# A change to a kernel

A Trainium2 kernel in Tile for eight cores. Each change is traced through the code before it is run; then its result is given, and at the end why.

## The inputs

From the reference program:

~~~python
kernel_name = 'mk_xattn_seq_d2_seqx_r4_e73dd4'
~~~

The reference program's inputs, by name, type and shape, before any split over the cores:

~~~text
x: bfloat16 [64, 128, 320]
ctx_768: bfloat16 [64, 128, 192]
L0_xattn_Wq: bfloat16 [320, 320]
L0_xattn_Wk: bfloat16 [192, 320]
L0_xattn_Wv: bfloat16 [192, 320]
L0_xattn_Wq_ca: bfloat16 [4, 320]
L0_xattn_Wk_ca: bfloat16 [192, 320]
L0_xattn_Wv_ca: bfloat16 [192, 320]
L0_xattn_Wout: bfloat16 [320, 320]
L0_xattn_b_out: bfloat16 [320]
L1_xattn_n1_g: bfloat16 [320]
L1_xattn_n1_b: bfloat16 [320]
L1_xattn_q1: bfloat16 [320, 320]
L1_xattn_k1: bfloat16 [320, 320]
L1_xattn_v1: bfloat16 [320, 320]
L1_xattn_o1_w: bfloat16 [320, 320]
L1_xattn_o1_b: bfloat16 [320]
L1_xattn_n2_g: bfloat16 [320]
L1_xattn_n2_b: bfloat16 [320]
L1_xattn_q2: bfloat16 [320, 320]
L1_xattn_k2: bfloat16 [192, 320]
L1_xattn_v2: bfloat16 [192, 320]
L1_xattn_o2_w: bfloat16 [320, 320]
L1_xattn_o2_b: bfloat16 [320]
L1_xattn_n3_g: bfloat16 [320]
L1_xattn_n3_b: bfloat16 [320]
L1_xattn_ff_w1: bfloat16 [320, 2560]
L1_xattn_ff_b1: bfloat16 [2560]
L1_xattn_ff_w2: bfloat16 [1280, 320]
L1_xattn_ff_b2: bfloat16 [320]
~~~

## The kernel

This version passes the check below.

~~~python
import concourse.bass as bass
import concourse.tile as tile
from concourse import mybir
from contextlib import ExitStack
F32 = mybir.dt.float32
BF = mybir.dt.bfloat16
AF = mybir.ActivationFunctionType
OP = mybir.AluOpType
AX = mybir.AxisListType
NB = 8
D = 320
DP = 384
C = 192
CP = 256
K3 = (0, 1, 2)
K2 = (0, 1)
SC0 = 40.0 ** -0.5
SC1 = 16.0 ** -0.5
RLO = 1e-30
RHI = 1e30
def input_shard_spec():
    ax = ("core_a", "core_b", "hbm")
    return {"x": (ax, None, None), "ctx_768": (ax, None, None)}
def kernel(tc: tile.TileContext, ins: dict, outs: list) -> None:
    nc = tc.nc
    out = outs[0]
    ins = {k: v[tuple(slice(None) for _ in v.shape)] for k, v in ins.items()}
    es = ExitStack()
    with es:
        cp = es.enter_context(tc.tile_pool(name="const", bufs=1))
        wp = es.enter_context(tc.tile_pool(name="work", bufs=2))
        att = ExitStack()
        ap_ = att.enter_context(tc.tile_pool(name="attc", bufs=1))
        ps = es.enter_context(tc.psum_pool(name="ps", bufs=1))
        def mm_ps(shape, dt=F32, name="mm"):
            return ps.tile(shape, dt, name=name, tag="mm", bufs=4)
        def ev(eng, o, i):
            if eng == "v":
                nc.vector.tensor_copy(out=o, in_=i)
            elif eng == "s":
                nc.scalar.copy(out=o, in_=i)
            else:
                nc.gpsimd.tensor_copy(out=o, in_=i)
        xg, cg = [], []
        for g in range(2):
            xg.append(ap_.tile([128, 4, DP], BF, name=f"x_in{g}"))
            cg.append(ap_.tile([128, 4, CP], BF, name=f"c_in{g}"))
        def load_act(g):
            nc.sync.dma_start(out=cg[g][:, :, 0:C], in_=ins["ctx_768"][4 * g : 4 * g + 4].rearrange("b s d -> s b d"))
            nc.scalar.dma_start(out=xg[g][:, :, 0:D], in_=ins["x"][4 * g : 4 * g + 4].rearrange("b s d -> s b d"))
        def alloc_w(name, rows, cols, pad=0, pool=None):
            return (pool or ap_).tile([128, (rows + 127) // 128, cols + pad], BF, name="w_" + name)
        def load_w(t, name, rows, cols, e0, e1):
            full = rows // 128
            src = ins[name]
            e0.dma_start(out=t[:, 0:full, 0:cols], in_=src[0 : full * 128, :].rearrange("(c p) n -> p c n", p=128))
            rem = rows - full * 128
            if rem:
                e1.dma_start(out=t[0:rem, full, 0:cols], in_=src[full * 128 : rows, :])
        wq = wp.tile([128, 3, DP], BF, name="w_wq", tag="bq")
        wk = wp.tile([128, 2, D], BF, name="w_wk", tag="bk")
        wv = alloc_w("wv", C, D)
        wqca = ap_.tile([4, DP], BF, name="wqca")
        wkca = alloc_w("wkca", C, D, 64)
        wvca = alloc_w("wvca", C, D, 64)
        wout = alloc_w("wout", D, D)
        q1 = alloc_w("q1", D, D, 64)
        k1 = alloc_w("k1", D, D, 64)
        v1 = alloc_w("v1", D, D)
        o1 = alloc_w("o1", D, D)
        q2 = alloc_w("q2", D, D, 64)
        k2 = alloc_w("k2", C, D, 64)
        v2 = alloc_w("v2", C, D)
        o2 = alloc_w("o2", D, D)
        w1 = alloc_w("w1", D, 2560, pool=cp)
        w2 = alloc_w("w2", 1280, D, pool=cp)
        vecs = cp.tile([6, DP], BF, name="vecs")
        b2bc = cp.tile([128, D], BF, name="b2bc")
        ident = cp.tile([128, 128], BF, name="ident")
        nc.gpsimd.memset(ident[:], 1.0)
        nc.gpsimd.affine_select(out=ident[:], in_=ident[:], pattern=[[-1, 128]], compare_op=OP.is_equal,
                                fill=0.0, base=0, channel_multiplier=1)
        nc.vector.memset(cg[0][:, :, C:CP], 0.0)
        nc.vector.memset(xg[0][:, :, D:DP], 0.0)
        nc.vector.memset(wk[64:128, 1, :], 0.0)
        nc.vector.memset(wq[64:128, 2, :], 0.0)
        nc.vector.memset(wqca[:, D:DP], 0.0)
        nc.vector.memset(cg[1][:, :, C:CP], 0.0)
        nc.vector.memset(xg[1][:, :, D:DP], 0.0)
        for t in (wv, wkca, wvca, k2, v2):
            nc.vector.memset(t[64:128, 1, :], 0.0)
        nc.vector.memset(wq[:, :, D:DP], 0.0)
        for t in (wkca, wvca):
            nc.vector.memset(t[:, :, D:DP], 0.0)
        for t in (wout, q1, k1, v1, o1, q2, o2, w1):
            nc.vector.memset(t[64:128, 2, :], 0.0)
        nc.vector.memset(vecs[:, D:DP], 0.0)
        load_act(0)
        load_w(wk, "L0_xattn_Wk", C, D, nc.sync, nc.sync)
        load_w(wq, "L0_xattn_Wq", D, D, nc.scalar, nc.scalar)
        nc.scalar.dma_start(out=wqca[:, 0:D], in_=ins["L0_xattn_Wq_ca"])
        load_w(wv, "L0_xattn_Wv", C, D, nc.sync, nc.sync)
        load_act(1)
        load_w(wkca, "L0_xattn_Wk_ca", C, D, nc.sync, nc.sync)
        load_w(wvca, "L0_xattn_Wv_ca", C, D, nc.sync, nc.sync)
        load_w(wout, "L0_xattn_Wout", D, D, nc.sync, nc.sync)
        load_w(q1, "L1_xattn_q1", D, D, nc.sync, nc.sync)
        load_w(k1, "L1_xattn_k1", D, D, nc.sync, nc.sync)
        load_w(v1, "L1_xattn_v1", D, D, nc.sync, nc.sync)
        load_w(o1, "L1_xattn_o1_w", D, D, nc.sync, nc.sync)
        load_w(k2, "L1_xattn_k2", C, D, nc.sync, nc.sync)
        load_w(v2, "L1_xattn_v2", C, D, nc.sync, nc.sync)
        load_w(q2, "L1_xattn_q2", D, D, nc.sync, nc.sync)
        load_w(o2, "L1_xattn_o2_w", D, D, nc.sync, nc.sync)
        load_w(w1, "L1_xattn_ff_w1", D, 2560, nc.sync, nc.sync)
        load_w(w2, "L1_xattn_ff_w2", 1280, D, nc.sync, nc.sync)
        def load_small():
            nc.gpsimd.dma_start(out=wout[64:65, 2, 0:D], in_=ins["L0_xattn_b_out"].unsqueeze(0))
            for i, n in enumerate(["n1_g", "n1_b", "n2_g", "n2_b", "n3_g", "n3_b"]):
                nc.gpsimd.dma_start(out=vecs[i : i + 1, 0:D], in_=ins["L1_xattn_" + n].unsqueeze(0))
            nc.gpsimd.dma_start(out=o1[64:65, 2, 0:D], in_=ins["L1_xattn_o1_b"].unsqueeze(0))
            nc.gpsimd.dma_start(out=o2[64:65, 2, 0:D], in_=ins["L1_xattn_o2_b"].unsqueeze(0))
            nc.gpsimd.dma_start(out=w1[64:65, 2, :], in_=ins["L1_xattn_ff_b1"].unsqueeze(0))
            nc.gpsimd.dma_start(out=b2bc[:], in_=ins["L1_xattn_ff_b2"].unsqueeze(0).to_broadcast([128, D]))
        neghalf = cp.tile([128, 4], F32, name="neghalf")
        nc.vector.memset(neghalf[:], -0.5)
        sel4 = ap_.tile([128, 4], BF, name="sel4")
        nc.gpsimd.memset(sel4[:], 1.0)
        nc.gpsimd.affine_select(out=sel4[:], in_=sel4[:], pattern=[[-1, 4]], compare_op=OP.is_equal,
                                fill=0.0, base=-124, channel_multiplier=1)
        rsel = ap_.tile([128, 4, 4, 8, 4], BF, name="rsel")
        nc.vector.memset(rsel[:], 0.0)
        for b in range(4):
            nc.vector.tensor_copy(out=rsel[:, b, b], in_=sel4[:].unsqueeze(1).to_broadcast([128, 8, 4]))
        hmask = ap_.tile([128, 8], F32, name="hmask")
        hm4 = ap_.tile([128, 8, 4], F32, name="hm4")
        nc.gpsimd.memset(hm4[:], 1.0)
        nc.gpsimd.affine_select(out=hm4[:], in_=hm4[:], pattern=[[-4, 8], [-32, 4]], compare_op=OP.is_ge,
                                fill=0.0, base=0, channel_multiplier=1)
        nc.gpsimd.affine_select(out=hm4[:], in_=hm4[:], pattern=[[4, 8], [32, 4]], compare_op=OP.is_ge,
                                fill=0.0, base=3, channel_multiplier=-1)
        nc.vector.tensor_reduce(out=hmask[:], in_=hm4[:], op=OP.add, axis=AX.X)
        hm = ap_.tile([128, 3, 8], F32, name="hm")
        nc.gpsimd.memset(hm[:], 1.0)
        nc.gpsimd.affine_select(out=hm[:], in_=hm[:], pattern=[[128, 3], [-40, 8]], compare_op=OP.is_ge,
                                fill=0.0, base=0, channel_multiplier=1)
        nc.gpsimd.affine_select(out=hm[:], in_=hm[:], pattern=[[-128, 3], [40, 8]], compare_op=OP.is_ge,
                                fill=0.0, base=39, channel_multiplier=-1)
        par4 = ap_.tile([128, 4], F32, name="par4")
        nc.gpsimd.memset(par4[:], 1.0)
        nc.gpsimd.affine_select(out=par4[:], in_=par4[:], pattern=[[-32, 4]], compare_op=OP.is_ge,
                                fill=0.0, base=0, channel_multiplier=1)
        nc.gpsimd.affine_select(out=par4[:], in_=par4[:], pattern=[[32, 4]], compare_op=OP.is_ge,
                                fill=0.0, base=15, channel_multiplier=-1)
        par = ap_.tile([128, 2], F32, name="par")
        nc.vector.tensor_reduce(out=par[:, 0:1], in_=par4[:], op=OP.add, axis=AX.X)
        nc.vector.tensor_scalar(out=par[:, 1:2], in0=par[:, 0:1], scalar1=-1.0, scalar2=1.0, op0=OP.mult, op1=OP.add)
        va0 = [ap_.tile([128, 4, 8, 41], BF, name=f"va0_{g}") for g in range(2)]
        xa = [ap_.tile([128, 4, 8, 41], BF, name=f"xa_{g}") for g in range(2)]
        va1 = [ap_.tile([128, 4, 20, 17], BF, name=f"va1_{g}") for g in range(2)]
        va2 = [ap_.tile([128, 4, 20, 17], BF, name=f"va2_{g}") for g in range(2)]
        vwm = [ap_.tile([128, 4, D], BF, name=f"vwm_{g}") for g in range(2)]
        gts = [ap_.tile([128, 128], BF, name=f"gt_{g}") for g in range(2)]
        abuf = [ap_.tile([128, 4, DP], BF, name=f"a_{g}") for g in range(2)]
        lnh = [cp.tile([128, 4, DP], BF, name=f"lnh_{g}") for g in range(2)]
        yb = [cp.tile([128, 4, D], F32, name=f"y_{g}") for g in range(2)]
        hTs = [cp.tile([128, 3, 512], BF, name=f"h3T{g}") for g in range(2)]
        rcs = cp.tile([128, 2, 4, 56], F32, name="rcs")
        ones = cp.tile([128, 128], BF, name="ones")
        nc.vector.memset(ones[:], 1.0)
        for g in range(2):
            nc.vector.memset(xa[g][:, :, :, 40:41], 1.0)
            nc.vector.memset(va0[g][:, :, :, 40:41], 1.0)
            nc.vector.memset(vwm[g][:], 0.0)
            for t in (abuf[g], lnh[g]):
                nc.vector.memset(t[:, :, D:DP], 0.0)
                nc.vector.memset(t[:, :, D : D + 1], 1.0)
            nc.vector.memset(va1[g][:, :, :, 16:17], 1.0)
            nc.vector.memset(va2[g][:, :, :, 16:17], 1.0)
        def t3():
            return wp.tile([128, 3, 512], BF, name="T", tag="T3", bufs=3)
        def tr_b(src, dst, b, n, eng):
            p = mm_ps([128, n, 128], BF)
            for c in range(n):
                nc.tensor.transpose(p[:, c, :], src[:, b, 128 * c : 128 * c + 128], ident[:])
            ev(eng, dst[:, :, 128 * b : 128 * b + 128], p[:])
        def proj_T(w, ks, lo, src):
            p = mm_ps([128, 512])
            for c in ks:
                nc.tensor.matmul(p[:], lhsT=w[:, c, lo : lo + 128], rhs=src[:, c, :], start=(c == 0), stop=(c == ks[-1]))
            return p
        def proj_v(w, ks, src, dst, nh, dh, b, eng):
            p = mm_ps([128, D])
            for c in ks:
                nc.tensor.matmul(p[:], lhsT=src[:, c, 128 * b : 128 * b + 128], rhs=w[:, c, 0:D],
                                 start=(c == 0), stop=(c == ks[-1]))
            ev(eng, dst[:, b, :, 0:dh], p[:].rearrange("p (h d) -> p h d", h=nh))
        def s_tile():
            return ps.tile([128, 4, 512], F32, name="s", tag="s", bufs=1)
        exps = []
        def p_tile(long):
            return wp.tile([128, 4, 512], BF, name="pT", tag="pM" if long else "pT", bufs=2 if long else 3)
        def exp_tile(s, nk, scale, long=False):
            t = p_tile(long)
            exps.append(nc.scalar.activation(out=t[0:nk], in_=s[0:nk], func=AF.Exp, scale=scale))
            return t
        def safe_tile(groups, nk, scale, long=False):
            t = p_tile(long)
            for j, items in enumerate(groups):
                s = s_tile()[:, 0, :]
                for i, (q, k) in enumerate(items):
                    nc.tensor.matmul(s[:, 128 * i : 128 * i + nk], lhsT=q, rhs=k, start=True, stop=True)
                sv = s.rearrange("p (i k) -> p i k", i=4)[:, :, 0:nk]
                mx = wp.tile([128, 4], F32, name="smx", tag="smx")
                nc.vector.tensor_reduce(out=mx[:], in_=sv, op=OP.max, axis=AX.X)
                d = wp.tile([128, 4, 128], F32, name="sd", tag="sd")
                nc.vector.tensor_tensor(out=d[:, :, 0:nk], in0=sv, in1=mx[:].unsqueeze(2).to_broadcast([128, 4, nk]),
                                        op=OP.subtract)
                e = wp.tile([128, 4, 128], BF, name="se", tag="se", bufs=1)
                nc.scalar.activation(out=e[:, :, 0:nk], in_=d[:, :, 0:nk], func=AF.Exp, scale=scale)
                p = ps.tile([128, 4, 512], BF, name="sT", tag="s", bufs=1)[:, 0, :]
                for i in range(4):
                    nc.tensor.transpose(p[0:nk, 128 * i : 128 * i + 128], e[:, i, 0:nk], ident[:])
                nc.vector.tensor_copy(out=t[0:nk, j, :], in_=p[0:nk, :])
            return t
        def pv(slots, nk, va, b, nh, dh, dst, rc):
            o = ps.tile([128, nh, dh + 1], F32, name="pv", tag="mm", bufs=4)
            for h in range(nh):
                t, j, off = slots[(b, h)]
                nc.tensor.matmul(o[:, h, :], lhsT=t[0:nk, j, off : off + 128], rhs=va[0:nk, b, h, :], start=True, stop=True)
            nc.vector.reciprocal(out=rc, in_=o[:, :, dh])
            nc.vector.tensor_tensor(out=dst[:, b, 0:D].rearrange("p (h d) -> p h d", h=nh), in0=o[:, :, 0:dh],
                                    in1=rc.unsqueeze(2).to_broadcast([128, nh, dh]), op=OP.mult)
        def ln_b(g, b):
            y, h = yb[g][:, b, :], lnh[g]
            st = wp.tile([128, 6], F32, name="st", tag="st", bufs=8)
            mv = wp.tile([128, 2], F32, name="mv", tag="mv", bufs=8)
            rs = wp.tile([128, 1], F32, name="rs", tag="rs", bufs=8)
            nc.vector.bn_stats(out=st[:], in_=y)
            nc.vector.bn_aggr(out=mv[:], in_=st[:])
            ve = wp.tile([128, 1], F32, name="ve", tag="ve", bufs=8)
            nc.gpsimd.tensor_scalar(out=ve[:], in0=mv[:, 1:2], scalar1=1.0, scalar2=1e-5, op0=OP.mult, op1=OP.add)
            nc.gpsimd.tensor_tensor(out=rs[:], in0=ve[:], in1=neghalf[:, 0:1], op=OP.pow)
            nc.vector.tensor_scalar(out=h[:, b, 0:D], in0=y, scalar1=mv[:, 0:1], scalar2=rs[:, 0:1],
                                    op0=OP.subtract, op1=OP.mult)
        def ln3_tr(g, q):
            p = mm_ps([128, 3, 2, 128], BF)
            for e in range(2):
                for c in range(3):
                    nc.tensor.transpose(p[:, c, e, :], lnh[g][:, 2 * q + e, 128 * c : 128 * c + 128], ident[:])
            for c in range(3):
                dst = hTs[g][:, c, 256 * q : 256 * q + 256].rearrange("p (e s) -> p e s", e=2)
                if c == 1:
                    nc.vector.tensor_scalar(out=dst, in0=p[:, c], scalar1=gv[:, c, 4:5], scalar2=gv[:, c, 5:6],
                                            op0=OP.mult, op1=OP.add)
                else:
                    nc.scalar.activation(out=dst, in_=p[:, c], func=AF.Identity, scale=gv[:, c, 4:5], bias=gv[:, c, 5:6])
        def ln_tr(g, b):
            tr_b(lnh[g], hTs[g], b, 3, "s")
        def outproj_b(g, b, aT, w, resid, extra=None):
            p = mm_ps([128, D])
            for c in K3:
                nc.tensor.matmul(p[:], lhsT=aT[:, c, 128 * b : 128 * b + 128], rhs=w[:, c, 0:D],
                                 start=(c == 0), stop=(c == 2 and extra is None))
            if extra is not None:
                nc.tensor.matmul(p[:], lhsT=extra[0][:], rhs=extra[1][:, b, :], start=False, stop=True)
            nc.vector.tensor_tensor(out=yb[g][:, b, :], in0=p[:], in1=resid[:, b, 0:D], op=OP.add)
            ln_b(g, b)
        wqp = ap_.tile([128, 3, 8, 64], BF, name="wqp")
        wkp = ap_.tile([128, 2, 8, 64], BF, name="wkp")
        nc.gpsimd.memset(wkp[:, :, :, 40:64], 0.0)
        nc.gpsimd.memset(wqp[:, :, :, 40:64], 0.0)
        for c in K2:
            nc.vector.tensor_copy(out=wkp[:, c, :, 0:40], in_=wk[:, c, :].rearrange("p (h d) -> p h d", h=8))
        for c in K3:
            nc.vector.tensor_copy(out=wqp[:, c, :, 0:40], in_=wq[:, c, 0:D].rearrange("p (h d) -> p h d", h=8))
        wqpv = wqp[:].rearrange("p c h d -> p c (h d)")
        wkpv = wkp[:].rearrange("p c h d -> p c (h d)")
        wqcab = ap_.tile([128, 3, 4, 8, 4], BF, name="wqcab")
        wqT = ap_.tile([128, 3, DP], BF, name="wqT")
        def prep_l0():
            tp = mm_ps([128, 3, 4], BF)
            for c in K3:
                nc.tensor.transpose(tp[:, c, :], wqca[:, 128 * c : 128 * c + 128], ident[0:4, 0:4])
            for c in K3:
                nc.vector.tensor_tensor(out=wqcab[:, c],
                                        in0=tp[:, c, :].unsqueeze(1).unsqueeze(1).to_broadcast([128, 4, 8, 4]),
                                        in1=hm[:, c, :].unsqueeze(1).unsqueeze(3).to_broadcast([128, 4, 8, 4]), op=OP.mult)
            for c in K3:
                tp = mm_ps([128, DP], BF)
                for c2 in K3:
                    nc.tensor.transpose(tp[:, 128 * c2 : 128 * c2 + 128], wq[:, c2, 128 * c : 128 * c + 128], ident[:])
                ev("v", wqT[:, c, :], tp[:])
        gv = cp.tile([128, 3, 6], F32, name="gv")
        bcol = ap_.tile([128, 2, 3, 128], BF, name="bcol")
        def prep_vecs():
            nc.vector.memset(bcol[:], 0.0)
            tp = mm_ps([128, 3, 6], BF)
            for c in K3:
                nc.tensor.transpose(tp[:, c, :], vecs[:, 128 * c : 128 * c + 128], ident[0:6, 0:6])
            ev("v", gv[:], tp[:])
            nc.vector.memset(gv[64:65, 2, 4:5], 1.0)
            for i in range(2):
                ev("v", bcol[:, i, :, 64], tp[:, :, 2 * i + 1])
        def dup3(w, ks):
            for c in ks:
                nc.vector.tensor_copy(out=w[:, c, 320:384], in_=w[:, c, 256:320])
        def fold(w, li, n, bias=True, off=0):
            sl = slice(off, off + n)
            if bias:
                p = mm_ps([128, 512])
                for c in K3:
                    nc.tensor.matmul(p[:, 0:n], lhsT=bcol[:, li, c, :], rhs=w[:, c, sl], start=(c == 0),
                                     stop=(c == 2))
                ev("v", w[64:128, 2, sl], p[64:128, 0:n])
            for c in K3:
                r = 64 if c == 2 else 128
                nc.gpsimd.tensor_scalar(out=w[0:r, c, sl], in0=w[0:r, c, sl], scalar1=gv[0:r, c, 2 * li : 2 * li + 1],
                                        scalar2=0.0, op0=OP.mult, op1=OP.add)
        st0 = {}
        def l0_front(g, first=True):
            x, ct = xg[g], cg[g]
            ctxT = wp.tile([128, 2, 512], BF, name="ctxT", tag="T2")
            xT = t3()
            qT = wp.tile([128, 4, 512], BF, name="qT0", tag="bq")
            kT = wp.tile([128, 4, 512], BF, name="kT0", tag="bk")
            for b in range(4):
                tr_b(ct, ctxT, b, 2, "sv"[b % 2])
                tr_b(x, xT, b, 3, "vs"[b % 2])
                yield 0.6
            for b in range(4):
                nc.gpsimd.tensor_copy(out=xa[g][:, b, :, 0:40], in_=x[:, b, 0:D].rearrange("p (h d) -> p h d", h=8))
            casel = wp.tile([128, 4, 64, 2], BF, name="casel", tag="casel", bufs=1)
            nc.gpsimd.tensor_copy(out=casel[:], in_=ct[:, :, 0:C].rearrange("p b (k e) -> p b k e", e=3)[:, :, :, 0:2])
            nc.gpsimd.tensor_copy(out=casel[:, :, 63, 1:2], in_=ct[:, :, 191:192])
            if g == 0 and first:
                prep_l0()
                yield 1.0
            cap = mm_ps([128, 128])
            for b in range(4):
                nc.tensor.matmul(cap[:], lhsT=rsel[:, b].rearrange("p b h t -> p (b h t)"),
                                 rhs=casel[:, b].rearrange("p k e -> p (k e)"), start=(b == 0), stop=(b == 3))
            caexp = wp.tile([128, 8, 128], BF, name="caexp", tag="caexp")
            nc.vector.tensor_tensor(out=caexp[:], in0=cap[:].unsqueeze(1).to_broadcast([128, 8, 128]),
                                    in1=hmask[:].unsqueeze(2).to_broadcast([128, 8, 128]), op=OP.mult)
            gp = mm_ps([128, 512])
            for c in K3:
                nc.tensor.matmul(gp[:], lhsT=wqcab[:, c].rearrange("p b h t -> p (b h t)"), rhs=xT[:, c, :],
                                 start=(c == 0), stop=(c == 2))
            for b in range(4):
                ev("v", gts[g][32 * b : 32 * b + 32, :], gp[32 * b : 32 * b + 32, 128 * b : 128 * b + 128])
            yield 1.2
            for m in range(4):
                ev("v" if m % 2 else "s", kT[:, m, :], proj_T(wkpv, K2, 128 * m, ctxT)[:])
                ev("s" if m % 2 else "v", qT[:, m, :], proj_T(wqpv, K3, 128 * m, xT)[:])
                yield 1.4
            for b in range(4):
                proj_v(wv, K2, ctxT, va0[g], 8, 40, b, "vs"[b % 2])
                yield 0.35
            cax = ctxT[:].rearrange("p c (b s) -> p c b s", b=4)[:, :, :, 124:128]
            kb = wp.tile([128, 3, 4, 8, 4], BF, name="kb", tag="kb", bufs=1)
            vb = wp.tile([128, 3, 4, 8, 4], BF, name="vb", tag="vb", bufs=1)
            for w, dst in ((wkca, kb), (wvca, vb)):
                p = mm_ps([128, 3, 16])
                for m in K3:
                    for c in K2:
                        nc.tensor.matmul(p[:, m, :], lhsT=w[:, c, 128 * m : 128 * m + 128], rhs=cax[:, c],
                                         start=(c == 0), stop=(c == 1))
                for m in K3:
                    nc.vector.tensor_tensor(
                        out=dst[:, m],
                        in0=p[:, m, :].rearrange("p (b t) -> p b t", b=4).unsqueeze(2).to_broadcast([128, 4, 8, 4]),
                        in1=hm[:, m, :].unsqueeze(1).unsqueeze(3).to_broadcast([128, 4, 8, 4]), op=OP.mult)
                yield 0.4
            mp = mm_ps([128, 3, 128])
            for m in K3:
                for c in K3:
                    nc.tensor.matmul(mp[:, m, :], lhsT=wqT[:, c, 128 * m : 128 * m + 128],
                                     rhs=kb[:, c].rearrange("p b h t -> p (b h t)"), start=(c == 0), stop=(c == 2))
            msb = wp.tile([128, 3, 128], BF, name="msb", tag="msb")
            ev("v", msb[:], mp[:])
            vp = mm_ps([128, D])
            for c in K3:
                nc.tensor.matmul(vp[:], lhsT=vb[:, c].rearrange("p b h t -> p (b h t)"), rhs=wout[:, c, :],
                                 start=(c == 0), stop=(c == 2))
            for b in range(4):
                ev("v", vwm[g][32 * b : 32 * b + 32, b, :], vp[32 * b : 32 * b + 32, :])
            yield 1.0
            st0[g] = (ctxT, qT, kT, caexp, msb)
        def l0_attn(g, safe=False):
            _, qT, kT, caexp, msb = st0[g]
            a1, a0 = lnh[g], abuf[g]
            a1T, a0T = t3(), t3()
            ca, sl0 = {}, {}
            def ca_round(hh):
                rows = [slice(32 * b, 32 * b + 32) for b in range(4)]
                if safe:
                    t = safe_tile([[(caexp[r, 4 * hh + k, :], gts[g][r, :]) for k in range(4)] for r in rows], 128, SC0)
                else:
                    s = s_tile()
                    for b, r in enumerate(rows):
                        nc.tensor.matmul(s[:, b, :], lhsT=gts[g][r, :],
                                         rhs=caexp[r, 4 * hh : 4 * hh + 4, :].rearrange("p h k -> p (h k)"),
                                         start=True, stop=True)
                    t = exp_tile(s, 128, SC0)
                for b in range(4):
                    for k in range(4):
                        ca[(b, 4 * hh + k)] = (t, b, 128 * k)
            def scores(q):
                def op(e, j, k):
                    cols = slice(128 * (2 * q + e), 128 * (2 * q + e) + 128)
                    keys = slice(128 * (2 * q + e), 128 * (2 * q + e) + 124)
                    rows = slice(64 * j, 64 * j + 64)
                    return qT[rows, k, cols], kT[rows, k, keys]
                if safe:
                    t = safe_tile([[op(e, j, k) for k in range(4)] for e in range(2) for j in range(2)], 124, SC0)
                else:
                    s = s_tile()
                    for e in range(2):
                        for k in range(4):
                            for j in range(2):
                                qq, kk = op(e, j, k)
                                nc.tensor.matmul(s[0:124, 2 * e + j, 128 * k : 128 * k + 128], lhsT=kk, rhs=qq,
                                                 start=True, stop=True)
                    t = exp_tile(s, 124, SC0)
                for e in range(2):
                    for j in range(2):
                        for k in range(4):
                            sl0[(2 * q + e, 2 * k + j)] = (t, 2 * e + j, 128 * k)
            ca_round(0)
            yield 0.6
            ca_round(1)
            yield 0.6
            for i in range(11):
                if i in (0, 2):
                    scores(i // 2)
                if 1 <= i <= 4:
                    tr_b(a1, a1T, i - 1, 3, "s")
                yield 0.7
                if i < 4:
                    pv(ca, 128, xa[g], i, 8, 40, a1, rcs[:, g, i, 0:8])
                if 2 <= i <= 5:
                    tr_b(a0, a0T, i - 2, 3, "s")
                yield 0.6
                if 1 <= i <= 4:
                    pv(sl0, 124, va0[g], i - 1, 8, 40, a0, rcs[:, g, i - 1, 8:16])
                if i == 5:
                    s3 = mm_ps([128, 128])
                    for b in range(4):
                        for c in K3:
                            nc.tensor.matmul(s3[:, 32 * b : 32 * b + 32], lhsT=a1T[:, c, 128 * b : 128 * b + 128],
                                             rhs=msb[:, c, 32 * b : 32 * b + 32], start=(c == 0), stop=(c == 2))
                    mx = wp.tile([128, 32], F32, name="mx3", tag="mx3")
                    s3v = s3[:].rearrange("p (n t) -> p n t", t=4)
                    nc.vector.tensor_reduce(out=mx[:], in_=s3v, op=OP.max, axis=AX.X)
                    e3 = wp.tile([128, 32, 4], F32, name="e3", tag="e3")
                    nc.vector.tensor_tensor(out=e3[:], in0=s3v, in1=mx[:].unsqueeze(2).to_broadcast([128, 32, 4]),
                                            op=OP.subtract)
                    nc.scalar.activation(out=e3[:], in_=e3[:], func=AF.Exp, scale=SC0)
                    sm = wp.tile([128, 32], F32, name="sm3", tag="sm3")
                    nc.vector.tensor_reduce(out=sm[:], in_=e3[:], op=OP.add, axis=AX.X)
                    nc.vector.reciprocal(out=sm[:], in_=sm[:])
                    p3 = wp.tile([128, 128], BF, name="p3", tag="p3")
                    nc.vector.tensor_tensor(out=p3[:].rearrange("p (n t) -> p n t", t=4), in0=e3[:],
                                            in1=sm[:].unsqueeze(2).to_broadcast([128, 32, 4]), op=OP.mult)
                if i == 6:
                    tp3 = mm_ps([128, 128], BF)
                    nc.tensor.transpose(tp3[:], p3[:], ident[:])
                    p3T = wp.tile([128, 128], BF, name="p3T", tag="p3T")
                    ev("v", p3T[:], tp3[:])
                if 6 <= i <= 9:
                    outproj_b(g, i - 6, a0T, wout, xg[g], extra=(p3T, vwm[g]))
                if 7 <= i <= 10:
                    ln_tr(g, i - 7)
                yield 0.6
        def l1_attn(g, wq_, wk_, wv_, wo_, ctx, va, ro, safe=False):
            hT = hTs[g]
            kin, ks = (st0[g][0], K2) if ctx else (hT, K3)
            qm = wp.tile([128, 2, 3, 4, 128], BF, name="qm", tag="bq")
            kt = wp.tile([128, 3, 512], BF, name="kt", tag="bk")
            def qproj(m):
                p = proj_T(wq_, K3, 128 * m, hT)
                pv4 = p[:].rearrange("p (b s) -> p b s", b=4)
                nc.scalar.mul(out=qm[:, 0, m], in_=pv4, mul=par[:, 0:1])
                nc.vector.tensor_scalar(out=qm[:, 1, m], in0=pv4, scalar1=par[:, 1:2], scalar2=None, op0=OP.mult)
            def kproj(m):
                ev("s", kt[:, m, :], proj_T(wk_, ks, 128 * m, kin)[:])
            def vproj(b):
                proj_v(wv_, ks, kin, va, 20, 16, b, "vs"[b % 2])
            if ctx:
                for m in (2, 0, 1):
                    kproj(m)
                    yield 0.6
                for b in range(4):
                    vproj(b)
                    yield 0.4
                for m in (2, 0, 1):
                    qproj(m)
                    yield 0.8
            else:
                for m in (2, 0, 1):
                    qproj(m)
                    yield 0.8
                    kproj(m)
                    yield 0.8
                for b in range(4):
                    vproj(b)
                    yield 0.5
            slots = {}
            def round_(items, long=False):
                if safe:
                    t = safe_tile([[(qm[32 * j : 32 * j + 32, e, m, b, :], kt[32 * j : 32 * j + 32, m, 128 * b : 128 * b + 128])
                                    for b, m in items[j] for e in range(2)] for j in range(4)], 128, SC1, long)
                else:
                    s = s_tile()
                    for i in range(2):
                        for j in range(4):
                            b, m = items[j][i]
                            nc.tensor.matmul(s[:, j, 256 * i : 256 * i + 256],
                                             lhsT=kt[32 * j : 32 * j + 32, m, 128 * b : 128 * b + 128],
                                             rhs=qm[32 * j : 32 * j + 32, :, m, b, :], start=True, stop=True)
                    t = exp_tile(s, 128, SC1, long)
                for j in range(4):
                    for i in range(2):
                        b, m = items[j][i]
                        hb = 8 * m + 2 * (j if m < 2 else j % 2)
                        slots[(b, hb)] = (t, j, 256 * i)
                        slots[(b, hb + 1)] = (t, j, 256 * i + 128)
            round_([[(0, 2), (1, 2)], [(0, 2), (1, 2)], [(2, 2), (3, 2)], [(2, 2), (3, 2)]], long=True)
            yield 1.0
            a = abuf[g]
            aT = t3()
            for i in range(7):
                if i < 4:
                    round_([[(i, 0), (i, 1)] for _ in range(4)])
                if 2 <= i <= 5:
                    tr_b(a, aT, i - 2, 3, "v")
                yield 0.8
                if 1 <= i <= 4:
                    pv(slots, 128, va, i - 1, 20, 16, a, rcs[:, g, i - 1, ro : ro + 20])
                yield 0.6
                if 2 <= i <= 5:
                    outproj_b(g, i - 2, aT, wo_, yb[g])
                if ctx:
                    if i in (4, 6):
                        ln3_tr(g, i // 2 - 2)
                elif 3 <= i <= 6:
                    ln_tr(g, i - 3)
                yield 0.9
        def chain(g, safe=False):
            yield from l0_front(g, first=not safe)
            yield from l0_attn(g, safe)
            yield from l1_attn(g, q1, k1, v1, o1, False, va1[g], 16, safe)
            yield from l1_attn(g, q2, k2, v2, o2, True, va2[g], 36, safe)
        def prep1():
            load_small()
            prep_vecs()
            yield 1.0
            dup3(k1, K3)
            dup3(q1, K3)
            for w in (q1, v1):
                fold(w, 0, w.shape[2])
                yield 1.0
            fold(k1, 0, DP, bias=False)
            yield 1.0
        def prep2():
            dup3(q2, K3)
            dup3(k2, K2)
            fold(q2, 1, DP)
            yield 1.0
        def weave(gens):
            live = [list(x) for x in gens]
            while live:
                cur = min(live, key=lambda x: x[0])
                try:
                    cur[0] += next(cur[1])
                except StopIteration:
                    live.remove(cur)
        weave([(0.0, chain(0)), (8.0, chain(1)), (9.0, prep1()), (14.0, prep2())])
        def ff_tiles():
            return [wp.tile([128, 512], BF, name="ff", tag="ff", bufs=10) for _ in range(10)]
        def ff1(g, lo, hi, f, after=()):
            hT, n = hTs[g], hi - lo
            for m in range(10):
                pg = mm_ps([128, 512])
                for c in K3:
                    nc.tensor.matmul(pg[:, 0:n], lhsT=w1[:, c, 1280 + 128 * m : 1408 + 128 * m], rhs=hT[:, c, lo:hi],
                                     start=(c == 0), stop=(c == 2))
                gl = wp.tile([128, 512], F32, name="gl", tag="sd")
                act = nc.scalar.activation(out=gl[:, 0:n], in_=pg[:, 0:n], func=AF.Gelu)
                for e in after:
                    tc.add_manual_dep(act.ins, e.ins.name,
                                      mybir.DependencyInfo(mybir.DependencyClass.NoSync, mybir.DependencyReason.DATA),
                                      reason="one activation table after the other")
                pa = mm_ps([128, 512])
                for c in K3:
                    nc.tensor.matmul(pa[:, 0:n], lhsT=w1[:, c, 128 * m : 128 * m + 128], rhs=hT[:, c, lo:hi],
                                     start=(c == 0), stop=(c == 2))
                nc.vector.tensor_tensor(out=f[m][:, lo:hi], in0=pa[:, 0:n], in1=gl[:, 0:n], op=OP.mult)
        f0 = ff_tiles()
        ff1(0, 0, 512, f0, after=exps[-3:])
        cnt = cp.tile([128, 2], F32, name="cnt")
        cntb = cp.tile([128, 2], BF, name="cntb")
        tot = ps.tile([128, 1], F32, name="tot", tag="mm", bufs=4)
        for g in range(2):
            r = rcs[:, g].rearrange("p b h -> p (b h)")
            ok = wp.tile([128, 224], F32, name="ok", tag="ok", bufs=1)
            nc.vector.tensor_scalar(out=ok[:], in0=r, scalar1=RLO, scalar2=None, op0=OP.is_ge)
            nc.vector.scalar_tensor_tensor(out=ok[:], in0=r, scalar=RHI, in1=ok[:], op0=OP.is_le, op1=OP.mult)
            nc.vector.tensor_reduce(out=cnt[:, g : g + 1], in_=ok[:], op=OP.add, axis=AX.X)
            nc.vector.tensor_copy(out=cntb[:, g : g + 1], in_=cnt[:, g : g + 1])
            nc.tensor.matmul(tot[:], lhsT=ones[:], rhs=cntb[:, g : g + 1], start=(g == 0), stop=(g == 1))
        badi = cp.tile([1, 1], mybir.dt.int32, name="badi")
        nc.vector.tensor_scalar(out=badi[:], in0=tot[0:1, :], scalar1=128.0 * 448.0, scalar2=None, op0=OP.is_lt)
        bad = nc.values_load(badi[0:1, 0:1], min_val=0, max_val=1)
        with tc.If(bad > 0, preferred_fallthrough_block=False):
            for g in range(2):
                for _ in chain(g, safe=True):
                    pass
            ff1(0, 0, 512, f0)
        att.close()
        fp = es.enter_context(tc.tile_pool(name="ffp", bufs=1))
        res = fp.tile([128, NB, D], BF, name="res")
        pieces = [(0, 2), (2, 4), (4, 6), (6, 7), (7, 8)]
        every = [fp.tile([128, 8, hi - lo, D], BF, name=f"every{lo}") for lo, hi in pieces]
        outv = out[:, :, :].rearrange("(r b) s d -> b s r d", b=NB)
        for g in range(2):
            for b in range(4):
                nc.gpsimd.tensor_tensor(out=yb[g][:, b, :], in0=yb[g][:, b, :], in1=b2bc[:], op=OP.add)
        with tc.collective(replica_groups=[list(range(8))], shared_outs=[e[:] for e in every], sems=len(pieces)) as cc:
            def ff2(i, f):
                g, b = divmod(i, 4)
                p = mm_ps([128, D])
                for m in range(10):
                    nc.tensor.matmul(p[:], lhsT=f[m][:, 128 * b : 128 * b + 128], rhs=w2[:, m, :],
                                     start=(m == 0), stop=(m == 9))
                nc.vector.tensor_tensor(out=res[:, i, :], in0=p[:], in1=yb[g][:, b, :], op=OP.add)
                for k, (lo, hi) in enumerate(pieces):
                    if i == hi - 1:
                        inc = cc.remote_dma_broadcast_einops(
                            every[k][:].rearrange("p r b d -> p r (b d)"),
                            res[:, lo:hi, :].rearrange("p b d -> p (b d)"),
                            remote_sem=cc.sems[k], repeat="R p f -> S p R f")
                        cc.wait_inc(cc.sems[k], inc, acquire=[every[k][:]])
                        for j in range(lo, hi):
                            nc.sync.dma_start(out=outv[j], in_=every[k][:, :, j - lo, :])
            for b in range(4):
                ff2(b, f0)
            f1 = ff_tiles()
            for q in range(2):
                ff1(1, 256 * q, 256 * q + 256, f1)
                for b in range(2):
                    ff2(4 + 2 * q + b, f1)
~~~

## The check

Each version is built for the chip and then run in the instruction-level simulator with its race detector on. The run must end, and the outputs must be finite and agree with the reference within bounds. A version can fail by a data race, a semaphore race, a deadlock, NaN or inf, wrong values, a read of memory that it has not written, or a refusal by the build. The simulator fills memory that was never written with NaN and refuses most reads of bytes that still belong to an earlier tile. Tile gives a tile its slot at its first write; tiles of one tag take their slots in the order in which the code first writes them, while other ready work may be reordered; a deadlock over slots is found when the kernel is built. The race detector takes semaphore waits and drains, with what follows from them, as order. Queue order serves between TensorE's matmuls and transposes, except in the row-tile case below; on another engine it does not order a compute instruction's write after an earlier compute instruction's read, whatever the distance. It also counts as data races, when nothing orders them, two engines on one PSUM bank and 32-partition quadrant, reads included; two matmuls from different row tiles of one tiling mode into one bank and quadrant; and two Pool instructions in which different Q7 cores both read or both write the same 16 partitions, the cores being counted from each operand's start partition. A wait on an engine's compute instruction covers its earlier compute instructions. Most reads of SBUF or PSUM bytes last written under another tensor's name are refused, padding included.

## Change 1, to the kernel above

~~~diff
--- before.py
+++ after.py
@@ -207,7 +207,7 @@
         def safe_tile(groups, nk, scale, long=False):
             t = p_tile(long)
             for j, items in enumerate(groups):
-                s = s_tile()[:, 0, :]
+                s = mm_ps([128, 512], name="s")[:]
                 for i, (q, k) in enumerate(items):
                     nc.tensor.matmul(s[:, 128 * i : 128 * i + nk], lhsT=q, rhs=k, start=True, stop=True)
                 sv = s.rearrange("p (i k) -> p i k", i=4)[:, :, 0:nk]
@@ -218,7 +218,7 @@
                                         op=OP.subtract)
                 e = wp.tile([128, 4, 128], BF, name="se", tag="se", bufs=1)
                 nc.scalar.activation(out=e[:, :, 0:nk], in_=d[:, :, 0:nk], func=AF.Exp, scale=scale)
-                p = ps.tile([128, 4, 512], BF, name="sT", tag="s", bufs=1)[:, 0, :]
+                p = mm_ps([128, 512], BF, name="sT")[:]
                 for i in range(4):
                     nc.tensor.transpose(p[0:nk, 128 * i : 128 * i + 128], e[:, i, 0:nk], ident[:])
                 nc.vector.tensor_copy(out=t[0:nk, j, :], in_=p[0:nk, :])
@@ -579,26 +579,30 @@
         weave([(0.0, chain(0)), (8.0, chain(1)), (9.0, prep1()), (14.0, prep2())])
         def ff_tiles():
             return [wp.tile([128, 512], BF, name="ff", tag="ff", bufs=10) for _ in range(10)]
-        def ff1(g, lo, hi, f, after=()):
-            hT, n = hTs[g], hi - lo
-            for m in range(10):
+        def ff1_mm(p, col, g, lo, hi):
+            for c in K3:
+                nc.tensor.matmul(p, lhsT=w1[:, c, col : col + 128], rhs=hTs[g][:, c, lo:hi], start=(c == 0), stop=(c == 2))
+        def ff1_gelu(pg, n, after=()):
+            gl = wp.tile([128, 512], F32, name="gl", tag="sd")
+            act = nc.scalar.activation(out=gl[:, 0:n], in_=pg, func=AF.Gelu)
+            for e in after:
+                tc.add_manual_dep(act.ins, e.ins.name,
+                                  mybir.DependencyInfo(mybir.DependencyClass.NoSync, mybir.DependencyReason.DATA),
+                                  reason="one activation table after the other")
+            return gl
+        def ff1(g, lo, hi, f, ms=range(10), after=()):
+            n = hi - lo
+            for m in ms:
                 pg = mm_ps([128, 512])
-                for c in K3:
-                    nc.tensor.matmul(pg[:, 0:n], lhsT=w1[:, c, 1280 + 128 * m : 1408 + 128 * m], rhs=hT[:, c, lo:hi],
-                                     start=(c == 0), stop=(c == 2))
-                gl = wp.tile([128, 512], F32, name="gl", tag="sd")
-                act = nc.scalar.activation(out=gl[:, 0:n], in_=pg[:, 0:n], func=AF.Gelu)
-                for e in after:
-                    tc.add_manual_dep(act.ins, e.ins.name,
-                                      mybir.DependencyInfo(mybir.DependencyClass.NoSync, mybir.DependencyReason.DATA),
-                                      reason="one activation table after the other")
+                ff1_mm(pg[:, 0:n], 1280 + 128 * m, g, lo, hi)
+                gl = ff1_gelu(pg[:, 0:n], n, after)
                 pa = mm_ps([128, 512])
-                for c in K3:
-                    nc.tensor.matmul(pa[:, 0:n], lhsT=w1[:, c, 128 * m : 128 * m + 128], rhs=hT[:, c, lo:hi],
-                                     start=(c == 0), stop=(c == 2))
+                ff1_mm(pa[:, 0:n], 128 * m, g, lo, hi)
                 nc.vector.tensor_tensor(out=f[m][:, lo:hi], in0=pa[:, 0:n], in1=gl[:, 0:n], op=OP.mult)
-        f0 = ff_tiles()
-        ff1(0, 0, 512, f0, after=exps[-3:])
+        def ff1_ahead(t):
+            for i in range(2):
+                ff1_mm(t[:, 2 * i, :], 1280 + 128 * (8 + i), 0, 0, 512)
+                ff1_mm(t[:, 2 * i + 1, :], 128 * (8 + i), 0, 0, 512)
         cnt = cp.tile([128, 2], F32, name="cnt")
         cntb = cp.tile([128, 2], BF, name="cntb")
         tot = ps.tile([128, 1], F32, name="tot", tag="mm", bufs=4)
@@ -612,12 +616,21 @@
             nc.tensor.matmul(tot[:], lhsT=ones[:], rhs=cntb[:, g : g + 1], start=(g == 0), stop=(g == 1))
         badi = cp.tile([1, 1], mybir.dt.int32, name="badi")
         nc.vector.tensor_scalar(out=badi[:], in0=tot[0:1, :], scalar1=128.0 * 448.0, scalar2=None, op0=OP.is_lt)
+        f0 = ff_tiles()
+        ff1(0, 0, 512, f0, range(3), after=exps[-3:])
         bad = nc.values_load(badi[0:1, 0:1], min_val=0, max_val=1)
-        with tc.If(bad > 0, preferred_fallthrough_block=False):
+        ff1(0, 0, 512, f0, range(3, 8))
+        last = s_tile()
+        ff1_ahead(last)
+        with tc.If(bad > 0, preferred_fallthrough_block=True):
             for g in range(2):
                 for _ in chain(g, safe=True):
                     pass
-            ff1(0, 0, 512, f0)
+            ff1(0, 0, 512, f0, range(8))
+            ff1_ahead(last)
+        for i in range(2):
+            gl = ff1_gelu(last[:, 2 * i, :], 512)
+            nc.vector.tensor_tensor(out=f0[8 + i][:], in0=last[:, 2 * i + 1, :], in1=gl[:], op=OP.mult)
         att.close()
         fp = es.enter_context(tc.tile_pool(name="ffp", bufs=1))
         res = fp.tile([128, NB, D], BF, name="res")
~~~

### Trace

1. The hunks, in order.
 - `safe_tile`, scores: `s` moves from tag "s" (one slot of four PSUM banks) to tag "mm" (four slots of one bank).
 - `safe_tile`, transposes: `p`, 128 x 512 bf16, moves from "s" to "mm".
 - `ff1` is split into `ff1_mm`, `ff1_gelu` and `ff1`, with a new argument `ms`. `ff1_ahead(t)` is new and writes a four-bank tile for m = 8, 9.
 - The creation of `f0` and its ff1 move below the `cnt`/`tot`/`badi` code. m = 0..2 come before `values_load`, m = 3..7 after it.
 - `last = s_tile()` is filled before the If. The fall-through argument becomes True. Inside the If ff1 runs m = 0..7 and `last` is refilled.
 - After the If, two Gelus and two multiplies produce `f0[8]` and `f0[9]`.

2. PSUM space. Tag "mm" has 4 slots of one bank and tag "s" has 1 slot of 4 x 512 x 4 B = 8 KiB, or 4 banks. That is 8 of 8, as before. The new `s` is 512 x 4 B = 2 KiB, exactly one bank. The new `p` is 1 KiB, padded to a bank. No SBUF tag is added: `gl` still uses "sd" at 2 KiB.

3. Can the safe path deadlock now that `last` holds the only "s" slot across the If? Inside the If, `chain(g, safe=True)` reaches `safe_tile` in `ca_round`, `scores` and `round_`. Each `s_tile()` and `exp_tile` there sits in the `else` of `if safe`. With `safe_tile` moved to "mm", nothing in the If requests "s". The first two hunks are what makes `last` possible, and the two edits agree.

4. Is a "mm" tile held while `safe_tile` takes two more? First trip j = 0: `s` is taken, four matmuls write it, and `tensor_reduce` and `tensor_tensor` read it. Then `p` is taken, written by four transposes and read by `tensor_copy`. For j = 1..3 the pattern repeats, so four rounds take 8 slots from a ring of four, each released by a reader that depends only on earlier work. Around it, `proj_T`, `pv` and `outproj_b` evacuate their tiles before the next call. `s3` and `tp3` at i = 5 and 6 are read in the same trip, and `scores` ran at i = 0 and 2. No cycle forms.

5. Bytes read in the moved tiles. For nk = 124, matmul i writes columns 128i..128i+123, and `sv` is cut to `[:, :, 0:nk]`. The transposes write `p[0:nk, 128*i : 128*i + 128]` for i = 0..3, and `tensor_copy` reads `p[0:nk, :]`. All of it is written under that tile's name. A bf16 transpose output of 128 unit-step columns pairs into aligned words.

6. Row tiles. Group j of `safe_tile` uses a single row range: `r` of 32 rows in `ca_round`, 64*j in `scores`, 32*j in `round_`. One bank therefore gets matmuls of one row tile, and a different row tile goes to the next "mm" slot. When a slot comes round again, its old tile has been read by VectorE after its matmuls completed. The Trainium skill's PSUM page makes different row tiles in one bank the danger; here the slot release separates them.

7. Order of "mm" first writes in the moved code. Now `tot` precedes ff1's tiles. `tot` needs `cntb`, which needs `rcs` of both chains, and those come from earlier "mm" tiles. Its reader is the `badi` operation. Nothing between waits on an ff1 tile. The ff1 trip m = 0 takes `pg`, then `pa`; Gelu frees `pg`, the multiply frees `pa`. With `tot` held, three slots still serve this.

8. Manual dependencies. `after=exps[-3:]` now covers m = 0..2 only. `exps` grows only in `exp_tile`, all called in the weave, so the named instructions precede. Could the Gelu of m = 3 run before the last Exp? `gl` comes from tag "sd", first written in code order, so m = 3 follows m = 2. Even if one did, the ScalarE page says a compiler pass puts a load before every activation needing one. This is a cost question only.

9. `values_load` moved ahead of m = 3..7. It reads `badi`, written by an earlier VectorE instruction. No printed line rewrites `badi` or loads another register before the If. An engine that waits at the load for `badi` depends on `tot`, whose two matmuls come earlier in code, and on VectorE work before it. No instruction of m = 3..7 is needed for `badi`. How the register itself is kept is not printed.

10. `ff1_ahead`. For i = 0 it writes bank 0 with columns 1280 + 1024 = 2304..2431 of `w1` and bank 1 with 1024..1151. For i = 1 it writes bank 2 with 2432..2559 and bank 3 with 1152..1279. The width of `w1` is 2560, so the last slice ends exactly at its end. Each output is 512 fp32, one bank, and each group starts with `start=(c == 0)`, so no group clears another's bits. The earlier loop used the same columns for m = 8, 9.

11. `last` before the If: "s" has one slot, so the first matmul waits until the last `exp_tile` has read its scores, as every `s_tile` did. Both operands exist: `hTs[0]` is finished by chain 0, `w1` by its loads and bias row.

12. Branch not taken: `last` holds the data written before the If, and `f0[0..7]` hold theirs. Branch taken: the chain rewrites `hTs[0]` and `yb`, ff1 rewrites `f0[0..7]`, and `ff1_ahead(last)` rewrites all four banks with `start=True`. Nothing reads `last` before the If, so the rewrite only follows TensorE writes. Both paths leave `f0` and `last` consistent with `hTs[0]`. The fall-through argument, by its name, chooses the layout of the branch, not its condition; its code is not printed.

13. After the If. Gelu reads bank 2i on ScalarE; the multiply reads bank 2i+1 on VectorE. For i = 1 Gelu (bank 2) can overlap VectorE on bank 1, which are different banks. The multiply has one PSUM input and one SBUF input, `gl[:]`, all 512 columns of which Gelu wrote with n = 512. Gate times value matches ff1.

14. `f0[8]` and `f0[9]` are first written after the If, in tag "ff" with 10 slots; nothing in the If creates "ff" tiles. `f1` is first written after the four `ff2(b, f0)` in code, so slots 0..9 are free in order. `ff2` reads `f0[8]` and `f0[9]` in full. `att.close()` comes later, and neither `last` nor `gl` lives in that pool.

15. Weighing. No fault was found. The riskiest new access is the Gelu read of `last` across the If; it is closed by the pre-If `ff1_ahead(last)`, the refill inside the block, and the moving of `safe_tile` off tag "s". What remains open is how the builder carries a PSUM tile and a register across the branch. The forecast is a pass.

Verdict before the run: it passes the check (chance of passing: 83 in 100).

### Result

The version deadlocked.

~~~text
concourse.bass_interp.DeadlockException: Deadlock detected!
Tile pT_2972 (needed by I-2989, InstTensorCopy from kernel.py::224) is waiting for a slot of tag 'pT' (without tag= or offset=, a tile's tag is its name) of pool 'work' (bufs=3); all of that tag's slots are held by pT_2727, pT_2796, pT_2865.
Tile mm_3041 (needed by I-3042, InstMatmult from kernel.py::185) is waiting for a slot of tag 'mm' (without tag= or offset=, a tile's tag is its name) of pool 'ps' (bufs=4); all of that tag's slots are held by sT_2984, sT_3001, sT_3018, sT_3035.
If the tiles on a line above must be live at the same time, raise bufs= for their tag or give some of them another tag.
Core 0, ins I-3043, InstMatmult from kernel.py::185 deadlocked waiting for instruction I-3042, InstMatmult from kernel.py::185 to start in instruction I-3043
Core 0, ins I-3044, InstMatmult from kernel.py::185 deadlocked waiting for instruction I-3042, InstMatmult from kernel.py::185 to start in instruction I-3044
Core 0, ins I-3045, InstTensorCopy from kernel.py::41 deadlocked waiting for instruction I-3042, InstMatmult from kernel.py::185 to complete in instruction I-3045
Core 0, ins I-3045, InstTensorCopy from kernel.py::41 deadlocked waiting for instruction I-3044, InstMatmult from kernel.py::185 to complete in instruction I-3045
Core 0, ins I-3047, InstMatmult from kernel.py::230 deadlocked waiting for instruction I-3042, InstMatmult from kernel.py::185 to start in instruction I-3047
Core 0, ins I-3048, InstMatmult from kernel.py::230 deadlocked waiting for instruction I-3042, InstMatmult from kernel.py::185 to start in instruction I-3048
Core 0, ins I-3048, InstMatmult from kernel.py::230 deadlocked waiting for instruction I-3047, InstMatmult from kernel.py::230 to start in instruction I-3048
Core 0, ins I-3049, InstMatmult from kernel.py::230 deadlocked waiting for instruction I-3042, InstMatmult from /
~~~

## Trying a fix

In the safe `l0_attn`, "pT" has three slots. The holders pT_2727, pT_2796 and pT_2865 are both `ca_round` tiles, read until `pv(ca, ...)` at i = 3, and `scores(0)`, read until `pv(sl0, ...)` at i = 2. `scores(1)`, pT_2972, comes earlier in i = 2, so I-2989 waits. Its four `sT` tiles, read only by such copies, fill "mm"; then `tr_b(a1, a1T, 1)` (mm_3041, I-3042) and the `pv` matmuls behind it (I-3047) cannot run, nor can the release. The line `p = mm_ps([128, 512], BF, name="sT")[:]` set this off: before, the blocked tiles held only "s". The message's end is cut. "s" must stay with `last`, so four probability tiles need slots. "pM" has two of equal size, idle here. The calls in `round_` fit: `pv` for round 0 precedes round 3.

~~~diff
--- before.py
+++ after.py
@@ -414,5 +414,5 @@
                     return qT[rows, k, cols], kT[rows, k, keys]
                 if safe:
-                    t = safe_tile([[op(e, j, k) for k in range(4)] for e in range(2) for j in range(2)], 124, SC0)
+                    t = safe_tile([[op(e, j, k) for k in range(4)] for e in range(2) for j in range(2)], 124, SC0, True)
                 else:
                     s = s_tile()
~~~

Both safe score tiles take "pM" and both `ca_round` tiles take "pT", so no copy out of `sT` waits for a later read. The long round of `l1_attn` finds a "pM" slot whose reads are earlier in the code, also for g = 1. Space is unchanged, since both tags exist with equal shapes. What could still show is a fault the deadlock hid, in carrying `last` or the register across the If. That risk is modest. Chance of passing: 85 in 100.

The patched version passed the check.

The pass confirms that moving both safe score tiles to "pM" removes the slot cycle. It does not show whether the safe branch was taken in the run, and the patched version was not run on a chip. The patch cures the fault and keeps the whole change. The safe scores now share the two "pM" slots with the long rounds.

## Why change 1 failed

The deciding rule comes from the message and the settled slot order: one tag's slots go to tiles in the order of the code, so an early tile whose reader is blocked keeps its slot while the work that would release it asks for a later one. Before the change, `sT` waited in tag "s", which left "mm" free for `pv`, and `pv` then freed the probability tile.

On a chip. The build stops while the instructions are being ordered, so no program exists and nothing reaches a chip.

The trace in hindsight. Step 4 went wrong: it rested on "each released by a reader that depends only on earlier work" and so ended in the false "No cycle forms". The reader of `p` also needs a slot for `t`. The step counted "mm" tiles but never asked when "pT" with `bufs=2 if long else 3` gives its slot, although `t` is first written by that reader.

The printed code shows it: `scores` at `if i in (0, 2)` can be set against the `pv` calls that stand later in the same trip and take tag "mm".

Step 3 asked about deadlock only for tag "s" and called the two edits consistent. Step 15 then counted the move off "s" as part of what closes the risk, whereas moving the transposes to "mm" created the cycle. The bank count of step 2 and the columns of step 10 hold.

To carry over. When a temporary PSUM tile moves to a tag that other work shares, check whether its reader writes into a tile that must itself wait for a slot. Then check whether the work that frees that slot needs a later tile of the shared tag, and whether the waiting temporaries can by then hold all of that tag's slots.
